# A change to a kernel

A Trainium2 kernel in Tile for eight cores. Each change is traced through the code before it is run; then its result is given, and at the end why.

## The kernel

This version passes the check below. Lines that stand in the diff are not repeated here, as marked.

~~~python
import numpy as np
import concourse.bass as bass
import concourse.tile as tile
from concourse import mybir
F32 = mybir.dt.float32
BF16 = mybir.dt.bfloat16
AF = mybir.ActivationFunctionType
OP = mybir.AluOpType
AX = mybir.AxisListType
H = 16
Q = 56
KV = 1500
NB = 2
ROWS = ("core_a", "core_b", "hbm")
GROUP = [list(range(8))]
def input_shard_spec():
    return {
        "x": (ROWS, None, None),
        "ctx_1024": (ROWS, None, None),
    }
def kernel(tc: tile.TileContext, ins: dict, outs: list) -> None:
    nc = tc.nc
    ins = {k: v[tuple(slice(None) for _ in v.shape)] for k, v in ins.items()}
    out = outs[0][:, :, :]
    pe, act, dve, pool = nc.tensor, nc.scalar, nc.vector, nc.gpsimd
    ident_d = nc.inline_tensor(np.eye(128, dtype=np.float32))
    with (
# ... lines 28 to 35 stand in the diff
            return W.tile(shape, dt, name=name)
        ctxn = wt("ctxn", [128, NB, 12, 130])
        wk = wt("wk", [128, H * 128])
        wv = wt("wv", [128, H * 128])
        wq = wt("wq", [128, 2, H * 128])
# ... lines 41 to 96 stand in the diff
            pool.affine_select(
                out=mask[64 * b : 64 * b + 64, :],
                in_=mask[64 * b : 64 * b + 64, :],
                pattern=[[-1, Q]],
                compare_op=OP.is_ge,
                fill=-3.0e38,
                base=0,
                channel_multiplier=1,
            )
        epsk = wt("epsk", [128, 1], F32)
        dve.memset(epsk[:], 128.0 * 1e-5)
        eps1 = wt("eps1", [128, 1], F32)
        dve.memset(eps1[:], 1e-5)
        g2 = wt("g2", [128, 1], F32)
        dve.tensor_mul(g2[:], gg[:, 0:1], gg[:, 1:2])
        bf = wt("bf", [128, 3, 2], F32)
# ... lines 113 to 130 stand in the diff
                        qk_ps[:, 2 * i + m, :],
                        lhsT=w_[:, c, 8 * m : 8 * m + 8, :],
                        rhs=xT[:, c, :],
                        start=(c == 0),
                        stop=(c == 1),
                    )
        qT = wt("qT", [128, 2, 128])
        kT = wt("kT", [128, 2, 128])
        for m in range(2):
            dve.tensor_scalar(qT[:, m, :], qk_ps[:, m, :], bf[:, 0, m : m + 1], 0.25, op0=OP.add, op1=OP.mult)
            dve.tensor_scalar(kT[:, m, :], qk_ps[:, 2 + m, :], bf[:, 1, m : m + 1], None, op0=OP.add)
        kbd = wt("kbd", [128, 2, NB, 8, Q])
        for m in range(2):
            for b in range(NB):
                pool.tensor_mul(
                    kbd[:, m, b],
                    kT[:, m, 64 * b : 64 * b + Q].unsqueeze(1).to_broadcast([128, 8, Q]),
                    bd8[:].unsqueeze(2).to_broadcast([128, 8, Q]),
# ... lines 149 to 161 stand in the diff
                v_ps[:].rearrange("p (g r d) -> p g r d", g=8, r=2),
                bd2[:].unsqueeze(1).unsqueeze(3).to_broadcast([112, 8, 2, 16]),
            )
# ... lines 165 to 171 stand in the diff
                    lhsT=qT[:, m, 64 * b : 64 * b + 64],
                    rhs=kbd[:, m, b],
                    start=True,
                    stop=True,
                )
            dve.tensor_add(
                s_sb[:, 8 * m : 8 * m + 8, :],
                s_ps[:],
                mask[:].unsqueeze(1).to_broadcast([128, 8, Q]),
# ... lines 181 to 199 stand in the diff
                    y_ps[64 * b : 64 * b + 64, 32 * g : 32 * g + 32],
                    lhsT=pT[:, g, 64 * b : 64 * b + 64],
                    rhs=vbd[b][:, g],
                    start=True,
                    stop=True,
                )
        y = wt("y", [128, H, 16])
# ... lines 207 to 219 stand in the diff
        def layernorm(r, dst, p0, n):
            st = S.tile([128, 6], F32, name="st", tag="st")
            mv = S.tile([128, 2], F32, name="mv", tag="mv")
            rstd = S.tile([128, 1], F32, name="rstd", tag="rstd")
            sl = slice(p0, p0 + n)
            dve.bn_stats(st[sl], r)
            dve.bn_aggr(mv[sl], st[sl])
            lt = S.tile([128, 1], F32, name="lt", tag="lt")
            act.activation(lt[sl], mv[sl, 1:2], AF.Ln, bias=eps1[sl])
            act.activation(rstd[sl], lt[sl], AF.Exp, scale=-0.5)
            dve.tensor_scalar(dst, r, mv[sl, 0:1], rstd[sl], op0=OP.subtract, op1=OP.mult)
        r1 = wt("r1", [128, 256], F32)
        dve.tensor_add(r1[:], o_ps[:], x_in[:])
        x1 = wt("x1", [128, 256], F32)
# ... lines 234 to 240 stand in the diff
        for c in range(2):
            dve.tensor_copy(
                x1T[:, c], x1t_ps[:, c, :].rearrange("p (b q) -> p b q", b=NB)[:, :, 0:Q]
# ... lines 244 to 257 stand in the diff
                    pe.matmul(
                        q_ps[:, i, :],
                        lhsT=wq[:, c, 128 * h : 128 * h + 128],
                        rhs=x1T[:, c],
                        start=(c == 0),
                        stop=(c == 1),
# ... lines 264 to 270 stand in the diff
            qh = S.tile([128, 4, NB * Q], BF16, name="qh", tag="qh")
            dve.scalar_tensor_tensor(
                qh[:].rearrange("p a b -> p (a b)"),
                q_ps[:].rearrange("p a b -> p (a b)"),
                g2[:],
                rq[:],
# ... lines 277 to 460 stand in the diff
            cc.remote_dma_broadcast_einops(every[:], final[:], remote_sem=recv, repeat="R p f -> S p R f")
            cc.wait_inc(recv, 16, acquire=[every[:]])
        o4 = out.rearrange("(r b) i e -> b i r e", b=NB)
        for b in range(NB):
            nc.sync.dma_start(o4[b], every[64 * b : 64 * b + Q])
~~~

## The check

Each version is built for the chip and then run in the instruction-level simulator with its race detector on. The run must end, and the outputs must be finite and agree with the reference within bounds. A version can fail by a data race, a semaphore race, a deadlock, NaN or inf, wrong values, a read of memory that it has not written, or a refusal by the build. The simulator fills memory that was never written with NaN and refuses most reads of bytes that still belong to an earlier tile. Tile gives a tile its slot at its first write; tiles of one tag take their slots in the order in which the code first writes them, while other ready work may be reordered; a deadlock over slots is found when the kernel is built.

## Change 1, to the kernel above

~~~diff
--- before.py
+++ after.py
@@ -28,8 +28,8 @@
         nc.allow_low_precision(reason="0/1 tables"),
         tc.sbuf_pool(name="w", bufs=1) as W,
         tc.sbuf_pool(name="work", bufs=2) as S,
-        tc.psum_pool(name="kp", bufs=2) as KP,
-        tc.psum_pool(name="av", bufs=3) as AV,
+        tc.psum_pool(name="kp", bufs=5) as KP,
+        tc.psum_pool(name="av", bufs=2) as AV,
         tc.psum_pool(name="ss", bufs=1) as SSP,
     ):
         def wt(name, shape, dt=BF16):
@@ -41,56 +41,66 @@
         wo = wt("wo", [128, H, 256])
         p1n = wt("p1n", [128, 8, 256])
         p2n = wt("p2n", [128, 2, 1024])
-        sq_w = wt("sq_w", [128, 2, H, 16])
-        sk_w = wt("sk_w", [128, 2, H, 16])
-        sv_w = wt("sv_w", [128, 2, H, 16])
+        sq_w = wt("sq_w", [128, H, 2, 16])
+        sk_w = wt("sk_w", [128, H, 2, 16])
+        sv_w = wt("sv_w", [128, H, 2, 16])
         so_w = wt("so_w", [128, 2, 256])
         x_in = wt("x_in", [128, 256])
         bqkv = wt("bqkv", [128, 3, 2])
         gg = wt("gg", [128, 2])
         rows = wt("rows", [1, 256 + 1024 + 256])
-        ctx = ins["ctx_1024"]
+        act.preload_act_table_set("natural_log_exp_and_others")
         dve.memset(x_in[:], 0.0)
+        cx = [ins["ctx_1024"][b].rearrange("(p t) c -> p t c", t=12) for b in range(NB)]
+        def ld_ctx(eng, b, k):
+            eng.dma_start(ctxn[0:125, b, 4 * k : 4 * k + 4, 0:128], cx[b][:, 4 * k : 4 * k + 4, :])
+        def ld_row(eng, nm, a, n):
+            eng.dma_start(rows[:, a : a + n], ins[nm].rearrange("(o e) -> o e", o=1))
+        sp = nc.sync
+        ld_ctx(sp, 0, 0)
+        sp.dma_start(wk[:, 0:1024], ins["L0_xattn_Wk"][:, 0:1024])
         for b in range(NB):
-            nc.sync.dma_start(ctxn[0:125, b, :, 0:128], ctx[b].rearrange("(p t) c -> p t c", t=12))
-            if b == 0:
-                nc.sync.dma_start(wk[:], ins["L0_xattn_Wk"])
-        for b in range(NB):
-            nc.scalar.dma_start(x_in[64 * b : 64 * b + Q, :], ins["x"][b])
-        for w_, nm in ((sq_w, "L0_attn_Wq"), (sk_w, "L0_attn_Wk"), (sv_w, "L0_attn_Wv")):
-            for c in range(2):
-                nc.gpsimd.dma_start(
-                    w_[:, c], ins[nm][:, 128 * c : 128 * c + 128, :].rearrange("h p d -> p h d")
-                )
+            act.dma_start(x_in[64 * b : 64 * b + Q, :], ins["x"][b])
+        for w_, nm, eng in (
+            (sq_w, "L0_attn_Wq", act),
+            (sk_w, "L0_attn_Wk", pool),
+            (sv_w, "L0_attn_Wv", pool),
+        ):
+            eng.dma_start(w_[:], ins[nm].rearrange("h (p j) d -> p h j d", j=2))
+        ld_ctx(sp, 0, 1)
+        sp.dma_start(wk[:, 1024:2048], ins["L0_xattn_Wk"][:, 1024:2048])
         for i, nm in enumerate(("L0_attn_bq", "L0_attn_bk", "L0_attn_bv")):
-            nc.gpsimd.dma_start(
+            pool.dma_start(
                 bqkv[:, i, :], ins[nm].rearrange("h d -> (h d)").rearrange("(c p) -> p c", p=128)
             )
-        nc.sync.dma_start(so_w[:], ins["L0_attn_Wo"].rearrange("(c p) e -> p c e", p=128))
-        nc.gpsimd.dma_start(rows[:, 0:256], ins["L0_attn_bo"].rearrange("(o e) -> o e", o=1))
-        nc.gpsimd.dma_start(rows[:, 256:1280], ins["L0_ffn_proj1_bias"].rearrange("(o e) -> o e", o=1))
-        nc.gpsimd.dma_start(rows[:, 1280:1536], ins["L0_ffn_proj2_bias"].rearrange("(o e) -> o e", o=1))
-        nc.gpsimd.dma_start(gg[:, 0:1], ins["L0_xattn_gq"].rearrange("(p o) -> p o", o=1))
-        nc.gpsimd.dma_start(gg[:, 1:2], ins["L0_xattn_gk"].rearrange("(p o) -> p o", o=1))
-        nc.sync.dma_start(wq[:], ins["L0_xattn_Wq"].rearrange("(c p) n -> p c n", p=128))
-        nc.sync.dma_start(wv[:], ins["L0_xattn_Wv"])
-        nc.sync.dma_start(wo[:], ins["L0_xattn_Wo"].rearrange("(h p) e -> p h e", p=128))
-        nc.sync.dma_start(p1n[:], ins["L0_ffn_proj1"].rearrange("(j p) e -> p j e", p=128))
-        nc.sync.dma_start(p2n[:], ins["L0_ffn_proj2"].rearrange("(c p) n -> p c n", p=128))
-        ident_f = wt("ident_f", [128, 128], F32)
+        ld_ctx(sp, 0, 2)
+        sp.dma_start(so_w[:], ins["L0_attn_Wo"].rearrange("(c p) e -> p c e", p=128))
+        sp.dma_start(wq[:], ins["L0_xattn_Wq"].rearrange("(c p) n -> p c n", p=128))
+        ld_row(pool, "L0_attn_bo", 0, 256)
+        pool.dma_start(gg[:, 0:1], ins["L0_xattn_gq"].rearrange("(p o) -> p o", o=1))
+        pool.dma_start(gg[:, 1:2], ins["L0_xattn_gk"].rearrange("(p o) -> p o", o=1))
+        for k in range(3):
+            ld_ctx(sp, 1, k)
+        ld_row(pool, "L0_ffn_proj1_bias", 256, 1024)
+        ld_row(pool, "L0_ffn_proj2_bias", 1280, 256)
+        sp.dma_start(p1n[:], ins["L0_ffn_proj1"].rearrange("(j p) e -> p j e", p=128))
+        sp.dma_start(p2n[:], ins["L0_ffn_proj2"].rearrange("(c p) n -> p c n", p=128))
+        sp.dma_start(wv[:], ins["L0_xattn_Wv"])
+        sp.dma_start(wo[:], ins["L0_xattn_Wo"].rearrange("(h p) e -> p h e", p=128))
+        def band(t, n, width):
+            pool.memset(t, 1.0)
+            for base, cm, st in ((0, 1, -width), (width - 1, -1, width)):
+                pool.affine_select(
+                    out=t, in_=t, pattern=[[st, n]], compare_op=OP.is_ge, fill=0.0, base=base, channel_multiplier=cm
+                )
         ident = wt("ident", [128, 128])
-        nc.sync.dma_start(ident_f[:], ident_d[:, :])
-        dve.tensor_copy(ident[:], ident_f[:])
+        band(ident[:], 128, 1)
         ones = wt("ones", [128, 128])
         dve.memset(ones[:], 1.0)
         bd8 = wt("bd8", [128, 8])
-        dve.tensor_reduce(
-            bd8[:], ident_f[:].rearrange("p (h d) -> p h d", d=16), axis=AX.X, op=OP.add
-        )
+        band(bd8[:], 8, 16)
         bd2 = wt("bd2", [112, 2])
-        dve.tensor_reduce(
-            bd2[:], ident_f[0:112, 0:112].rearrange("p (h d) -> p h d", d=56), axis=AX.X, op=OP.add
-        )
+        band(bd2[:], 2, 56)
         mask = wt("mask", [128, Q], F32)
         pool.memset(mask[:], 0.0)
         for b in range(NB):
@@ -113,18 +123,24 @@
         dve.tensor_copy(bf[:], bqkv[:])
         for b in range(NB):
             pool.memset(ctxn[0:125, b, :, 128:129], 1.0)
+        x2b = wt("x2b", [128, 256])
+        pool.memset(x2b[:], 0.0)
+        x2 = wt("x2", [128, 256], F32)
+        pool.memset(x2[:], 0.0)
         def rsqrt(dst, src, bias, scale=1.0, pre=None):
             tmp = S.tile([dst.shape[0], int(np.prod(dst.shape[1:]))], F32, name="ln_tmp", tag="ln_tmp")
             t = tmp[:]
             act.activation(t, src, AF.Ln, bias=bias, scale=scale)
             act.activation(dst, t, AF.Exp, scale=-0.5)
         xT = wt("xT", [128, 2, 128])
-        tp = AV.tile([128, 2, 128], BF16, name="tp", tag="av")
+        tp = KP.tile([128, 2, 128], BF16, name="tp", tag="kp")
         for c in range(2):
-            pe.transpose(tp[:, c, :], x_in[:, 128 * c : 128 * c + 128], ident[:])
+            pe.transpose(tp[:, c, :], x_in[:].rearrange("t (p j) -> t j p", j=2)[:, c, :], ident[:])
         dve.tensor_copy(xT[:], tp[:])
-        qk_ps = AV.tile([128, 4, 128], F32, name="qk_ps", tag="av")
-        for i, w_ in enumerate((sq_w, sk_w)):
+        qk_ps = KP.tile([128, 4, 128], F32, name="qk_ps", tag="kp")
+        for i, raw in enumerate((sq_w, sk_w)):
+            w_ = wt(f"qkw{i}", [128, 2, H, 16])
+            dve.tensor_copy(w_[:], raw[:].rearrange("p h j d -> p j h d"))
             for m in range(2):
                 for c in range(2):
                     pe.matmul(
@@ -149,13 +165,13 @@
                 )
         vbd = []
         for b in range(NB):
-            v_ps = AV.tile([112, 256], F32, name="v_ps", tag="av")
+            v_ps = KP.tile([112, 256], F32, name="v_ps", tag="kp")
             for c in range(2):
                 xd = S.tile([128, 2, Q], BF16, name="xd", tag="xd", bufs=4)
                 pool.tensor_copy(
                     xd[:], xT[:, c, 64 * b : 64 * b + Q].unsqueeze(1).to_broadcast([128, 2, Q])
                 )
-                pe.matmul(v_ps[:], lhsT=xd[:], rhs=sv_w[:, c], start=(c == 0), stop=(c == 1))
+                pe.matmul(v_ps[:], lhsT=xd[:], rhs=sv_w[:, :, c, :], start=(c == 0), stop=(c == 1))
             vb = wt(f"vbd{b}", [112, 8, 2, 16])
             dve.tensor_mul(
                 vb[:],
@@ -165,7 +181,7 @@
             vbd.append(vb)
         s_sb = wt("s_sb", [128, H, Q], F32)
         for m in range(2):
-            s_ps = AV.tile([128, 8, Q], F32, name="s_ps", tag="av")
+            s_ps = KP.tile([128, 8, Q], F32, name="s_ps", tag="kp")
             for b in range(NB):
                 pe.matmul(
                     s_ps[64 * b : 64 * b + 64],
@@ -181,19 +197,19 @@
             )
         mx = wt("mx", [128, H], F32)
         dve.tensor_reduce(mx[:], s_sb[:], axis=AX.X, op=OP.max)
-        dve.tensor_sub(s_sb[:], s_sb[:], mx[:].unsqueeze(2).to_broadcast([128, H, Q]))
+        pool.tensor_sub(s_sb[:], s_sb[:], mx[:].unsqueeze(2).to_broadcast([128, H, Q]))
         prob = wt("prob", [128, H, Q])
         act.activation(prob[:], s_sb[:], AF.Exp)
         sm = wt("sm", [128, H], F32)
         dve.tensor_reduce(sm[:], prob[:], axis=AX.X, op=OP.add)
         rs = wt("rs", [128, H], F32)
         dve.reciprocal(rs[:], sm[:])
-        pt_ps = AV.tile([112, 8, 128], BF16, name="pt_ps", tag="av")
+        pt_ps = KP.tile([112, 8, 128], BF16, name="pt_ps", tag="kp")
         for g in range(8):
             pe.transpose(pt_ps[:, g, :], prob[:, 2 * g : 2 * g + 2, :], ident[:])
         pT = wt("pTs", [112, 8, 128])
         act.copy(pT[:], pt_ps[:])
-        y_ps = AV.tile([128, 256], F32, name="y_ps", tag="av")
+        y_ps = KP.tile([128, 256], F32, name="y_ps", tag="kp")
         for b in range(NB):
             for g in range(8):
                 pe.matmul(
@@ -207,13 +223,13 @@
         dve.tensor_mul(
             y[:], y_ps[:].rearrange("p (h d) -> p h d", h=H), rs[:].unsqueeze(2).to_broadcast([128, H, 16])
         )
-        yt_ps = AV.tile([128, 2, 128], BF16, name="yt_ps", tag="av")
+        yt_ps = KP.tile([128, 2, 128], BF16, name="yt_ps", tag="kp")
         yT = wt("yT", [128, 2, 128])
         for m in range(2):
             pe.transpose(yt_ps[:, m, :], y[:, 8 * m : 8 * m + 8, :], ident[:])
         for m in range(2):
             dve.tensor_scalar(yT[:, m, :], yt_ps[:, m, :], bf[:, 2, m : m + 1], None, op0=OP.add)
-        o_ps = AV.tile([128, 256], F32, name="o_ps", tag="av")
+        o_ps = KP.tile([128, 256], F32, name="o_ps", tag="kp")
         for m in range(2):
             pe.matmul(o_ps[:], lhsT=yT[:, m, :], rhs=so_w[:, m, :], start=(m == 0), stop=False)
         pe.matmul(o_ps[:], lhsT=ones[0:1, :], rhs=rows[:, 0:256], start=False, stop=True)
@@ -234,7 +250,7 @@
         layernorm(r1[:], x1[:], 0, 128)
         x1b = wt("x1b", [128, 256])
         pool.tensor_copy(x1b[:], x1[:])
-        x1t_ps = AV.tile([128, 2, 128], BF16, name="x1t_ps", tag="av")
+        x1t_ps = KP.tile([128, 2, 128], BF16, name="x1t_ps", tag="kp")
         for c in range(2):
             pe.transpose(x1t_ps[:, c, :], x1b[:, 128 * c : 128 * c + 128], ident[:])
         x1T = wt("x1T", [128, 2, NB, Q])
@@ -244,14 +260,14 @@
             )
         wkT = wt("wkT", [128, H, 128])
         for g in range(2):
-            t_ps = AV.tile([128, 8, 128], BF16, name="t_ps", tag="av")
+            t_ps = KP.tile([128, 8, 128], BF16, name="t_ps", tag="kp")
             for i in range(8):
                 h = 8 * g + i
                 pe.transpose(t_ps[:, i, :], wk[:, 128 * h : 128 * h + 128], ident[:])
             dve.tensor_copy(wkT[:, 8 * g : 8 * g + 8, :], t_ps[:])
         qp = wt("qp", [128, NB, H, Q])
         for g in range(4):
-            q_ps = AV.tile([128, 4, NB * Q], F32, name="q_ps", tag="av")
+            q_ps = KP.tile([128, 4, NB * Q], F32, name="q_ps", tag="kp")
             for i in range(4):
                 h = 4 * g + i
                 for c in range(2):
@@ -264,7 +280,7 @@
                     )
             qs = S.tile([128, 4 * NB * Q], BF16, name="qs", tag="qs")
             act.activation(qs[:], q_ps[:].rearrange("p a b -> p (a b)"), AF.Square)
-            m_ps = AV.tile([128, 4 * NB * Q], F32, name="m_ps", tag="av")
+            m_ps = KP.tile([128, 4 * NB * Q], F32, name="m_ps", tag="kp")
             pe.matmul(m_ps[:], lhsT=ones[:], rhs=qs[:], start=True, stop=True)
             rq = S.tile([128, 4 * NB * Q], F32, name="rq", tag="rq")
             rsqrt(rq[:], m_ps[:], eps1[:], scale=1.0 / 128)
@@ -277,184 +293,231 @@
                 op0=OP.mult,
                 op1=OP.mult,
             )
-            qp_ps = AV.tile([128, 4, NB, Q], F32, name="qp_ps", tag="av")
+            qp_ps = KP.tile([128, 4, NB, Q], F32, name="qp_ps", tag="kp")
             for i in range(4):
                 pe.matmul(qp_ps[:, i], lhsT=wkT[:, 4 * g + i, :], rhs=qh[:, i, :], start=True, stop=True)
             for b in range(NB):
                 dve.tensor_copy(qp[:, b, 4 * g : 4 * g + 4, :], qp_ps[:, :, b, :])
-        ctxT = wt("ctxT", [128, NB, KV + 4])
-        for b in range(NB):
-            pool.memset(ctxT[:, b, KV : KV + 4], 0.0)
-            for g in range(2):
-                c_ps = KP.tile([128, 6, 128], BF16, name="c_ps", tag="kp")
-                for i in range(6):
-                    pe.transpose(c_ps[:, i, 0:125], ctxn[0:125, b, 6 * g + i, 0:128], ident[0:125, 0:125])
-                dst = ctxT[:, b, 750 * g : 750 * g + 750].rearrange("p (t k) -> p t k", t=6)
-                if g == 0:
-                    dve.tensor_copy(dst, c_ps[:, :, 0:125])
-                else:
-                    act.copy(dst, c_ps[:, :, 0:125])
-        def ffn_weights():
-            p1T = wt("p1T", [128, 2, 1024])
-            p2T = wt("p2T", [128, 8, 256])
-            for c in range(2):
-                t_ps = AV.tile([128, 8, 128], BF16, name="t_ps", tag="av")
-                for j in range(8):
-                    pe.transpose(t_ps[:, j, :], p1n[:, j, 128 * c : 128 * c + 128], ident[:])
-                dve.tensor_copy(p1T[:, c, :], t_ps[:].rearrange("p a b -> p (a b)"))
-                t_ps = AV.tile([128, 8, 128], BF16, name="t_ps", tag="av")
-                for j in range(8):
-                    pe.transpose(t_ps[:, j, :], p2n[:, c, 128 * j : 128 * j + 128], ident[:])
-                dve.tensor_copy(p2T[:, :, 128 * c : 128 * c + 128], t_ps[:])
-            return p1T, p2T
-        p1T, p2T = ffn_weights()
+        ctxT = wt("ctxT", [128, 6, 504])
+        pool.memset(ctxT[:, :, 500:504], 0.0)
+        def ctx_transpose(b, k):
+            c_ps = KP.tile([128, 4, 128], BF16, name="c_ps", tag="kp")
+            for i in range(4):
+                pe.transpose(c_ps[:, i, 0:125], ctxn[0:125, b, 4 * k + i, 0:128], ident[0:125, 0:125])
+            dst = ctxT[:, 3 * b + k, 0:500].rearrange("p (t k) -> p t k", t=4)
+            if k == 1:
+                act.copy(dst, c_ps[:, :, 0:125])
+            else:
+                dve.tensor_copy(dst, c_ps[:, :, 0:125])
+        p1T = wt("p1T", [128, 2, 1024])
+        p2T = wt("p2T", [128, 8, 256])
+        def ffn_weights(c):
+            t_ps = KP.tile([128, 8, 128], BF16, name="t_ps", tag="kp")
+            for j in range(8):
+                pe.transpose(t_ps[:, j, :], p1n[:, j, 128 * c : 128 * c + 128], ident[:])
+            act.copy(p1T[:, c, :], t_ps[:].rearrange("p a b -> p (a b)"))
+            t_ps = KP.tile([128, 8, 128], BF16, name="t_ps", tag="kp")
+            for j in range(8):
+                pe.transpose(t_ps[:, j, :], p2n[:, c, 128 * j : 128 * j + 128], ident[:])
+            dve.tensor_copy(p2T[:, :, 128 * c : 128 * c + 128], t_ps[:])
         ss_ps = SSP.tile([128, 6, 4, H], F32, name="ss_ps")
         rk = wt("rk", [128, 6, 4, H], F32)
         final = wt("final", [128, 256])
+        LAG = 6
         def norms(blk):
-            b, o = blk // 3, 500 * (blk % 3)
-            for hp in range(8):
-                k_ps = KP.tile([128, 2, 512], F32, name="k_ps", tag="kp")
-                for i in range(2):
-                    h = 2 * hp + i
+            sqs = {}
+            def reduce(h):
+                for t in range(4):
                     pe.matmul(
-                        k_ps[:, i, 0:503],
-                        lhsT=wk[:, 128 * h : 128 * h + 128],
-                        rhs=ctxT[:, b, o : o + 503],
+                        ss_ps[:, blk, t, h : h + 1],
+                        lhsT=sqs[h][:, 125 * t : 125 * t + 128],
+                        rhs=ones[:, 0:1],
                         start=True,
                         stop=True,
                     )
-                sq = S.tile([128, 2, 504], BF16, name="sq", tag="sq", bufs=4)
-                if hp % 8 in (2, 5, 7):
-                    kc = S.tile([128, 2, 504], BF16, name="kc", tag="kc", bufs=3)
-                    dve.tensor_copy(kc[:, :, 0:503], k_ps[:, :, 0:503])
-                    pool.tensor_mul(sq[:, :, 0:503], kc[:, :, 0:503], kc[:, :, 0:503])
+            for h in range(H):
+                k_ps = KP.tile([128, 512], F32, name="k_ps", tag="kp")
+                pe.matmul(
+                    k_ps[:, 0:503],
+                    lhsT=wk[:, 128 * h : 128 * h + 128],
+                    rhs=ctxT[:, blk, 0:503],
+                    start=True,
+                    stop=True,
+                )
+                sq = S.tile([128, 504], BF16, name="sq", tag="sq", bufs=10)
+                if h % 5 in (1, 3):
+                    kc = S.tile([128, 504], BF16, name="kc", tag="kc", bufs=4)
+                    dve.tensor_copy(kc[:, 0:503], k_ps[:, 0:503])
+                    pool.tensor_mul(sq[:, 0:503], kc[:, 0:503], kc[:, 0:503])
                 else:
-                    act.activation(sq[:, :, 0:503], k_ps[:, :, 0:503], AF.Square)
-                for i in range(2):
-                    for t in range(4):
-                        pe.matmul(
-                            ss_ps[:, blk, t, 2 * hp + i : 2 * hp + i + 1],
-                            lhsT=sq[:, i, 125 * t : 125 * t + 128],
-                            rhs=ones[:, 0:1],
-                            start=True,
-                            stop=True,
-                        )
+                    act.activation(sq[:, 0:503], k_ps[:, 0:503], AF.Square)
+                sqs[h] = sq
+                if h >= LAG:
+                    reduce(h - LAG)
+                yield
+            for h in range(H - LAG, H):
+                reduce(h)
             rsqrt(
                 rk[:, blk].rearrange("p a b -> p (a b)"),
                 ss_ps[:, blk].rearrange("p a b -> p (a b)"),
                 epsk[:],
             )
+            yield
         def attend(blk, av):
-            b, o = blk // 3, 500 * (blk % 3)
+            b = blk // 3
+            def weighted(tt, pr):
+                for i in range(7):
+                    w_ = pr[0:125, 128 * i : 128 * i + 128]
+                    if i < 6:
+                        parts = [(av[i // 3], 129 * (i % 3), 0, 129)]
+                    else:
+                        parts = [(av[0], 387, 0, 125), (av[1], 387, 125, 129)]
+                    for a_, at, lo, hi in parts:
+                        pe.matmul(
+                            a_[:, at : at + hi - lo],
+                            lhsT=w_,
+                            rhs=ctxn[0:125, b, tt, lo:hi],
+                            start=(tt == 0 and i % 3 == 0 and i < 6),
+                            stop=(tt == 11),
+                            skip_group_check=True,
+                        )
+            last = None
             for t in range(4):
                 tt = 4 * (blk % 3) + t
-                s_ps = KP.tile([128, H, 64], F32, name="st_ps", tag="kp")
+                sc = S.tile([128, H, Q], F32, name="sc", tag="sc", bufs=3)
                 for g in range(2):
+                    s_ps = KP.tile([128, 8, Q], F32, name="st_ps", tag="kp")
                     pe.matmul(
-                        s_ps[:, 8 * g : 8 * g + 8, 0:Q],
-                        lhsT=ctxT[:, b, o + 125 * t : o + 125 * t + 128],
+                        s_ps[:],
+                        lhsT=ctxT[:, blk, 125 * t : 125 * t + 128],
                         rhs=qp[:, b, 8 * g : 8 * g + 8, :],
                         start=True,
                         stop=True,
                     )
-                sc = S.tile([128, H, Q], F32, name="sc", tag="sc", bufs=3)
-                dve.tensor_mul(
-                    sc[:], s_ps[:, :, 0:Q], rk[:, blk, t, :].unsqueeze(2).to_broadcast([128, H, Q])
-                )
-                pr = S.tile([128, H * Q], BF16, name="pr", tag="pr", bufs=3)
+                    dve.tensor_mul(
+                        sc[:, 8 * g : 8 * g + 8],
+                        s_ps[:],
+                        rk[:, blk, t, 8 * g : 8 * g + 8].unsqueeze(2).to_broadcast([128, 8, Q]),
+                    )
+                pr = S.tile([128, H * Q], BF16, name="pr", tag="pr", bufs=4)
                 act.activation(pr[:], sc[:].rearrange("p a b -> p (a b)"), AF.Exp)
-                for i in range(7):
-                    pe.matmul(
-                        av[i // 3][:, 129 * (i % 3) : 129 * (i % 3) + 129],
-                        lhsT=pr[0:125, 128 * i : 128 * i + 128],
-                        rhs=ctxn[0:125, b, tt, 0:129],
-                        start=(tt == 0 and i % 3 == 0),
-                        stop=(tt == 11),
-                        skip_group_check=True,
-                    )
-        def tail(b, av):
+                if last is not None:
+                    weighted(*last)
+                last = (tt, pr)
+                yield
+            weighted(*last)
+            yield
+        def values(b, av):
             p0 = 64 * b
             rows_ = slice(p0, p0 + Q)
+            an = S.tile([128, 7, 128], BF16, name="an", tag="an")
+            rd = S.tile([128, 7], F32, name="rd", tag="rd", bufs=2)
+            v = [a_[:, 0:387].rearrange("p (n c) -> p n c", c=129) for a_ in av]
+            for k in range(2):
+                dve.reciprocal(rd[:, 3 * k : 3 * k + 3], v[k][:, :, 128])
+            dve.reciprocal(rd[:, 6:7], av[1][:, 390:391])
+            for k in range(2):
+                dve.tensor_mul(
+                    an[:, 3 * k : 3 * k + 3, :],
+                    v[k][:, :, 0:128],
+                    rd[:, 3 * k : 3 * k + 3].unsqueeze(2).to_broadcast([128, 3, 128]),
+                )
+            act.activation(an[:, 6, 0:125], av[0][:, 387:512], AF.Copy, scale=rd[:, 6:7])
+            act.activation(an[:, 6, 125:128], av[1][:, 387:390], AF.Copy, scale=rd[:, 6:7])
             at_ps = KP.tile([128, 7, 128], BF16, name="at_ps", tag="kp")
-            an = S.tile([128, 7, 128], BF16, name="an", tag="an")
-            for k in range(3):
-                n = 3 if k < 2 else 1
-                v = av[k][:, 0 : 129 * n].rearrange("p (n c) -> p n c", c=129)
-                rd = S.tile([128, 3], F32, name="rd", tag="rd", bufs=3)
-                dve.reciprocal(rd[:, 0:n], v[:, :, 128])
-                dve.tensor_mul(
-                    an[:, 3 * k : 3 * k + n, :],
-                    v[:, :, 0:128],
-                    rd[:, 0:n].unsqueeze(2).to_broadcast([128, n, 128]),
-                )
             for i in range(7):
                 pe.transpose(at_ps[:, i, :], an[:, i, :], ident[:])
             aT = S.tile([128, H * Q], BF16, name="aT", tag="aT")
-            act.copy(aT[:], at_ps[:].rearrange("p a b -> p (a b)"))
-            ot_ps = KP.tile([128, H, 64], F32, name="ot_ps", tag="kp")
-            for h in range(H):
-                pe.matmul(
-                    ot_ps[:, h, 0:Q],
-                    lhsT=wv[:, 128 * h : 128 * h + 128],
-                    rhs=aT[:, Q * h : Q * h + Q],
-                    start=True,
-                    stop=True,
-                )
+            af = at_ps[:].rearrange("p a b -> p (a b)")
+            act.copy(aT[:, 0:448], af[:, 0:448])
+            dve.tensor_copy(aT[:, 448:896], af[:, 448:896])
             oT = S.tile([128, H, Q], BF16, name="oT", tag="oT")
-            dve.tensor_copy(oT[:, 0:8], ot_ps[:, 0:8, 0:Q])
-            act.copy(oT[:, 8:16], ot_ps[:, 8:16, 0:Q])
-            xo_ps = AV.tile([128, 256], F32, name="xo_ps", tag="av")
+            for g in range(2):
+                ot_ps = KP.tile([128, 8, Q], F32, name="ot_ps", tag="kp")
+                for i in range(8):
+                    h = 8 * g + i
+                    pe.matmul(
+                        ot_ps[:, i, :],
+                        lhsT=wv[:, 128 * h : 128 * h + 128],
+                        rhs=aT[:, Q * h : Q * h + Q],
+                        start=True,
+                        stop=True,
+                    )
+                if g == 0:
+                    dve.tensor_copy(oT[:, 0:8], ot_ps[:])
+                else:
+                    act.copy(oT[:, 8:16], ot_ps[:])
+            xo_ps = KP.tile([128, 256], F32, name="xo_ps", tag="kp")
             for h in range(H):
                 pe.matmul(xo_ps[rows_], lhsT=oT[:, h, :], rhs=wo[:, h, :], start=(h == 0), stop=(h == 15))
             r2 = S.tile([128, 256], F32, name="r2", tag="r2")
             dve.tensor_add(r2[rows_], xo_ps[rows_], x1[rows_])
-            x2 = S.tile([128, 256], F32, name="x2", tag="x2")
             layernorm(r2[rows_], x2[rows_], p0, Q)
-            x2b = S.tile([128, 256], BF16, name="x2b", tag="x2b")
             dve.tensor_copy(x2b[rows_], x2[rows_])
-            xt_ps = AV.tile([128, 2, 64], BF16, name="xt_ps", tag="av")
+        def ffn():
+            xt_ps = KP.tile([128, 2, 128], BF16, name="xt_ps", tag="kp")
             for c in range(2):
-                pe.transpose(
-                    xt_ps[:, c, 0:Q], x2b[rows_, 128 * c : 128 * c + 128], ident[rows_, p0 : p0 + Q]
-                )
-            x2T = S.tile([128, 2, Q], BF16, name="x2T", tag="x2T")
-            dve.tensor_copy(x2T[:], xt_ps[:, :, 0:Q])
-            h_ps = KP.tile([128, 8, 64], F32, name="h_ps", tag="kp")
+                pe.transpose(xt_ps[:, c, :], x2b[:, 128 * c : 128 * c + 128], ident[:])
+            x2T = wt("x2T", [128, 2, 128])
+            dve.tensor_copy(x2T[:], xt_ps[:])
+            hT = wt("hT", [128, 8, 128])
+            for g in range(2):
+                h_ps = KP.tile([128, 4, 128], F32, name="h_ps", tag="kp")
+                for i in range(4):
+                    j = 4 * g + i
+                    pe.matmul(
+                        h_ps[:, i, :],
+                        lhsT=rows[:, 256 + 128 * j : 256 + 128 * j + 128],
+                        rhs=ones[0:1, :],
+                        start=True,
+                        stop=False,
+                    )
+                    for c in range(2):
+                        pe.matmul(
+                            h_ps[:, i, :],
+                            lhsT=p1T[:, c, 128 * j : 128 * j + 128],
+                            rhs=x2T[:, c, :],
+                            start=False,
+                            stop=(c == 1),
+                        )
+                act.activation(hT[:, 4 * g : 4 * g + 4, :], h_ps[:], AF.Gelu)
+            f_ps = KP.tile([128, 256], F32, name="f_ps", tag="kp")
+            pe.matmul(f_ps[:], lhsT=ones[0:1, :], rhs=rows[:, 1280:1536], start=True, stop=False)
             for j in range(8):
-                for c in range(2):
-                    pe.matmul(
-                        h_ps[:, j, 0:Q],
-                        lhsT=p1T[:, c, 128 * j : 128 * j + 128],
-                        rhs=x2T[:, c, :],
-                        start=(c == 0),
-                        stop=False,
-                    )
-                pe.matmul(
-                    h_ps[:, j, 0:Q],
-                    lhsT=rows[:, 256 + 128 * j : 256 + 128 * j + 128],
-                    rhs=ones[0:1, 0:Q],
-                    start=False,
-                    stop=True,
-                )
-            hT = S.tile([128, 8, Q], BF16, name="hT", tag="hT")
-            act.activation(hT[:], h_ps[:, :, 0:Q], AF.Gelu)
-            f_ps = AV.tile([128, 256], F32, name="f_ps", tag="av")
-            for j in range(8):
-                pe.matmul(f_ps[rows_], lhsT=hT[:, j, :], rhs=p2T[:, j, :], start=(j == 0), stop=False)
-            pe.matmul(f_ps[rows_], lhsT=ones[0:1, 0:Q], rhs=rows[:, 1280:1536], start=False, stop=True)
+                pe.matmul(f_ps[:], lhsT=hT[:, j, :], rhs=p2T[:, j, :], start=False, stop=(j == 7))
             r3 = S.tile([128, 256], F32, name="r3", tag="r3")
-            dve.tensor_add(r3[rows_], f_ps[rows_], x2[rows_])
-            layernorm(r3[rows_], final[rows_], p0, Q)
-        pool.memset(final[:], 0.0)
-        for b in range(NB):
-            av = None
-            for k in range(3):
-                norms(3 * b + k)
-            av = [AV.tile([128, 512], F32, name=f"av{k}", tag="av") for k in range(3)]
-            for k in range(3):
-                attend(3 * b + k, av)
-            tail(b, av)
+            dve.tensor_add(r3[:], f_ps[:], x2[:])
+            layernorm(r3[:], final[:], 0, 128)
+        def run(*gens):
+            for g in gens:
+                for _ in g:
+                    pass
+        def weave(slow, fast):
+            fast = iter(fast)
+            for _ in slow:
+                for _ in range(3):
+                    next(fast, None)
+            for _ in fast:
+                pass
+        for k in range(3):
+            ctx_transpose(0, k)
+            run(norms(k))
+        ctx_transpose(1, 0)
+        run(norms(3))
+        for c in range(2):
+            ffn_weights(c)
+        ctx_transpose(1, 1)
+        ctx_transpose(1, 2)
+        av = [AV.tile([128, 512], F32, name=f"av{k}", tag="av") for k in range(2)]
+        weave(attend(0, av), norms(4))
+        weave(attend(1, av), norms(5))
+        run(attend(2, av))
+        av2 = [AV.tile([128, 512], F32, name=f"av{k}", tag="av") for k in range(2)]
+        values(0, av)
+        for k in range(3):
+            run(attend(3 + k, av2))
+        values(1, av2)
+        ffn()
         every = wt("every", [128, 8, 256])
         with tc.collective(replica_groups=GROUP, shared_outs=[every[:]], sems=1) as cc:
             (recv,) = cc.sems
~~~

### Trace

1. Hunks in order.
- Pools: kp 2 to 5 bufs, av 3 to 2, ss 1.
- Loads: attention weights become [128,H,2,16]; context loads are cut in thirds and wk in halves; Wq moves to the act queue; ident, bd8 and bd2 are now built by `band` on pool; an activation table set is preloaded.
- x2b and x2 become W tiles, zeroed by pool. The x transpose takes stride-2 columns. qkw0 and qkw1 are added. Many PSUM tiles move from tag av to kp. One subtraction moves to pool.
- ctxT becomes [128,6,504], with `ctx_transpose(b, k)` and `ffn_weights(c)`.
- `norms` handles one head per tile with LAG 6. `attend` packs seven chunks into two banks and delays `weighted`.
- `tail` splits into `values` and one shared `ffn`; `run` and `weave` order the generators.

2. PSUM space. Widest kp tiles: k_ps 512×4 = 2048 B, pt_ps and t_ps 8×128×2 = 2048 B, st_ps 8×56×4 = 1792 B, qk_ps and h_ps 4×128×4 = 2048 B. Each is one bank. ss_ps is 6×4×16×4 = 1536 B. The banks come to 5 + 2 + 1 = 8, and there are 8. SBUF growth is modest (sq 10×1008 B, pr 4×1792 B, against smaller ctxT and sq tiles before) and nowhere near a limit.

3. Weight split. The load `"h (p j) d -> p h j d"` puts input row 2p+j at [p,h,j,:]. The transpose of `"t (p j) -> t j p"` at c gives xT[p,c,t] = x[t,2p+c]. q and k use `p h j d -> p j h d` copies indexed at c; v uses `sv_w[:, :, c, :]`. All three contract the same rows. Wq now arrives by act; x already went to a BF16 tile by act and Wo by sync, so a cast restriction would need Wq's dtype to differ from theirs. The dtype declarations are not printed; nothing shown makes it differ.

4. `band`. Width 1: p − j ≥ 0, then j − p ≥ 0, which is the identity. Width 16 over 8: p − 16j ≥ 0 and 15 − p + 16j ≥ 0, so j = p // 16. Width 56 over 2 works alike on 112 partitions. Each step on pool reads only partitions its own core wrote, and nothing touches PSUM. No later line uses ident_f or `ctx`; ident_d is merely unused.

5. Context indices. Loads k = 0, 1, 2 fill t = 0..11 of ctxn[0:125]. `ctx_transpose(b, k)` fills ctxT[:, 3b+k, 0:500] and the memset fills 500:504. `norms` reads 0:503. `attend` at t = 0 reads 0:128, at t = 3 reads 375:503. sq is written 0:503 and read to 503. Are the three extra rows harmful? They give finite scores, and `pr[0:125` drops them. Odd-count bf16 transposes zero one half-word after 125, at column 125 of a 128-wide row, which no copy reads.

6. Do the packed accumulators keep their sums? At tt = 0, i = 0 starts av[0] and i = 3 starts av[1]; the rest have start false. The Trainium skill's PSUM page says a first matmul clears bits over the whole bank, and a later one without the flag overwrites where the bit is clear. So i = 1, 2 at 129 and 258 overwrite, and i = 6 writes av[0][387:512] (125 columns) and av[1][387:391] (4 columns). At tt = 1..11 no start occurs, so every column adds. The last column used is 511. All tt = 0 matmuls wait for the same pr, so none is ready long before i = 0.

7. Read-back in `values`. Chunk 6 has context columns 0..124 in av[0] and 125, 126, 127, ones at 387..390 of av[1]. rd 6 comes from 390; `an[:, 6, 125:128]` takes 387:390. That matches. Columns 391:512 of av[1] are never read. The act copies take a [128,1] SBUF scale, an operand the instruction has.

8. Are two engines on one bank ordered? at_ps is read by act (0:448) and dve (448:896), and av by both. A same-bank read pair collides on silicon, but Tile serializes same-bank pairs of two engines within a tensor, which covers both tiles.

9. Slots and generators. In `norms`, h = 6 holds sq 0..6, seven of ten, then reduces 0. At h = 15 it reduces 9, then 10..15. `weave(attend(0), norms(4))`: five slow yields each advance fast three times, 15 of 17, and the last loop finishes it, rsqrt included. rk 4 and 5 are therefore written before attend(4) and attend(5). pr lives two of four. Each kp tile's consumers need only earlier tiles, except `q_ps`, whose `scalar_tensor_tensor` needs `rq` from the later `m_ps`; kp has five slots for the two. No cycle appears.

10. Now `ffn`. x2b and x2 rows 56..63 and 120..127 hold pool zeros; `values` fills rows 0:56 and 64:120. The transpose therefore reads only written bytes. Pad rows go through bias, Gelu and layernorm with eps1 and stay finite. `layernorm(r3[:], final[:], 0, 128)` writes all of final, so the removed memset is not missed. Shapes: p1T [128,128] with x2T [128,128] gives h_ps[:, i]; hT[:, j] with p2T[:, j] gives [128,256].

11. h_ps group order. Each i begins with `lhsT=rows[:, ...]`, `start=True`, and ends after c = 1. Bias matmuls need only rows and ones, while the c matmuls wait for x2T. Could the bias matmul of i = 1 issue before the c matmuls of i = 0? On silicon its first-matmul flag would clear i = 0's bits in the shared bank, and i = 0's c = 0 matmul would then overwrite its bias: finite, wrong values. In written order, i = 0 finishes before i = 1 starts and nothing is lost. Tile is described as giving two TensorE instructions in one bank of a tensor queue order, which keeps the written order if that order is an edge for the scheduler. The old code put the bias last. Read plainly, the rule closes it, though with less margin than the others. f_ps has one group per bank and no such exposure.

12. Remaining operands. `pool.tensor_sub` works on SBUF only, in place over the same elements. The strided lhsT and rhs are SBUF reads with dim 0 as partitions. The preload call names the set holding exp and ln; the Trainium skill does not say what the builder does with that call, and Gelu gets its own table load.

13. Weighing. No certain fault was met. The riskiest new access is the bias-first `start=True` into the four-group bank h_ps, closed by same-bank queue order on TensorE; if it opened, the result on silicon would be wrong values. Behind it stand the preload call and the table selects on bf16. The packed av banks are sound by the flag `i % 3 == 0 and i < 6`. The forecast is that the version passes.

Verdict before the run: it passes the check (chance of passing: 70 in 100).

### Result

The version passed the check.

## Why change 1 passed

A near version read memory that it had not written, or went out of bounds:

~~~text
concourse.bass_interp.WorkerFailure: Worker process crashed during simulation: 1 (exit code 1), 2 (exit code 1), 3 (exit code 1), 4 (exit code 1), 5 (exit code 1), 6 (exit code 1), 7 (exit code 1), 8 (exit code 1)
Worker 1 raised RuntimeError: Attempt to read data for sbuf tensor ctxT_441 (id: 78) accessed memory that's partially uninitialized
(The other workers' errors are in this exception's `raised`, and on stderr.)
~~~

From that version to this one:

~~~diff
--- before.py
+++ after.py
@@ -299,12 +299,11 @@
             for b in range(NB):
                 dve.tensor_copy(qp[:, b, 4 * g : 4 * g + 4, :], qp_ps[:, :, b, :])
-        ctxT = wt("ctxT", [128, NB, KV + 4])
-        for b in range(NB):
-            pool.memset(ctxT[:, b, KV : KV + 4], 0.0)
+        ctxT = wt("ctxT", [128, 6, 504])
+        pool.memset(ctxT[:, :, 500:504], 0.0)
         def ctx_transpose(b, k):
             c_ps = KP.tile([128, 4, 128], BF16, name="c_ps", tag="kp")
             for i in range(4):
                 pe.transpose(c_ps[:, i, 0:125], ctxn[0:125, b, 4 * k + i, 0:128], ident[0:125, 0:125])
-            dst = ctxT[:, b, 500 * k : 500 * k + 500].rearrange("p (t k) -> p t k", t=4)
+            dst = ctxT[:, 3 * b + k, 0:500].rearrange("p (t k) -> p t k", t=4)
             if k == 1:
                 act.copy(dst, c_ps[:, :, 0:125])
@@ -327,5 +326,4 @@
         LAG = 6
         def norms(blk):
-            b, o = blk // 3, 500 * (blk % 3)
             sqs = {}
             def reduce(h):
@@ -343,5 +341,5 @@
                     k_ps[:, 0:503],
                     lhsT=wk[:, 128 * h : 128 * h + 128],
-                    rhs=ctxT[:, b, o : o + 503],
+                    rhs=ctxT[:, blk, 0:503],
                     start=True,
                     stop=True,
@@ -367,5 +365,5 @@
             yield
         def attend(blk, av):
-            b, o = blk // 3, 500 * (blk % 3)
+            b = blk // 3
             def weighted(tt, pr):
                 for i in range(7):
@@ -392,5 +390,5 @@
                     pe.matmul(
                         s_ps[:],
-                        lhsT=ctxT[:, b, o + 125 * t : o + 125 * t + 128],
+                        lhsT=ctxT[:, blk, 125 * t : 125 * t + 128],
                         rhs=qp[:, b, 8 * g : 8 * g + 8, :],
                         start=True,
~~~

The easiest place to break was the three-column overhang in `norms`. Each block holds 500 context columns, but the reduction's last slice ends at 125·3 + 128 = 503, so `rhs` needs columns 500 to 502. The schedule runs `ctx_transpose(0, k)` and then `run(norms(k))`, so block 0 is read before block 1 is transposed.

The line that keeps this right is `pool.memset(ctxT[:, :, 500:504], 0.0)`, with `ctxT` shaped [128, 6, 504]. Every block owns its pad, written before any `norms`, and `ctx_transpose` fills 0:500 of the same block.

The near version had one row of KV + 4 columns per batch and a memset only at KV. Its `ctxT[:, b, o : o + 503]` for block 0 read columns 500 to 502, which only the later `ctx_transpose(0, 1)` writes. That matches the message, a partially uninitialized read of `ctxT_441`. The message does not name the instruction; the first `norms` matmul is likely. The earlier kernel used the same overhang safely because it transposed all the context before any `norms`.

The values carry no weight: `attend` uses `pr[0:125`, and the ones column multiplies only those rows. The deciding rule is the check's: a matmul whose `rhs` reads never-written memory fails.

The trace in hindsight. Step 5 decided it: it notes that the memset fills 500:504 and that `norms` reads 0:503. It does not say that blocks 0, 1 and 3 are read before the next block of their batch is transposed, which is why these need their own pad, and step 13 ranked `h_ps` as riskier.

Step 2 is false in "against smaller ctxT and sq tiles before": the old sq tile was 2·504·2 = 2016 B, larger than the new 1008 B; only the tag's total grew, from 8064 B to 10080 B.

Step 11 rested on a guess about the scheduler, and steps 3 and 12 left the load dtypes and the preload call open. The pass settles the build and simulator side of these; a chip run was not run.

To carry over. When transposes or loads are interleaved with the compute that reads them, check every slice that overhangs its block, and find which line writes the extra columns before that block's first read.
